# A change to a kernel

A Trainium2 kernel in raw Bass. Each change is traced through the code before it is run; then its result is given, and at the end why.

## The inputs

From the reference program:

~~~python
kernel_name = 'mk_perceiver_d1_seqx_r8_8b3013'
~~~

The reference program's inputs, by name, type and shape:

~~~text
x: float32 [16, 32, 128]
ctx_1024: float32 [16, 512, 128]
mask_1x1xSxS2_fk1: float32 [1, 1, 32, 512]
L0_xattn_wq_w: float32 [128, 128]
L0_xattn_wq_b: float32 [128]
L0_xattn_wk_w: float32 [128, 128]
L0_xattn_wk_b: float32 [128]
L0_xattn_wv_w: float32 [128, 128]
L0_xattn_wv_b: float32 [128]
L0_xattn_wo_w: float32 [128, 128]
L0_xattn_wo_b: float32 [128]
L0_attn_W_in: float32 [512, 128]
L0_attn_conv_w: float32 [256, 1, 4]
L0_attn_conv_b: float32 [256]
L0_attn_Wx: float32 [96, 256]
L0_attn_Wdt: float32 [256, 64]
L0_attn_bdt: float32 [256]
L0_attn_A_log: float32 [256, 16]
L0_attn_D: float32 [256]
L0_attn_conv_w_b: float32 [256, 1, 4]
L0_attn_conv_b_b: float32 [256]
L0_attn_Wx_b: float32 [96, 256]
L0_attn_Wdt_b: float32 [256, 64]
L0_attn_bdt_b: float32 [256]
L0_attn_A_b_log: float32 [256, 16]
L0_attn_D_b: float32 [256]
L0_attn_W_out: float32 [128, 256]
L0_ffn_gate_w: float32 [16, 128]
L0_ffn_ws_in: float32 [128, 128]
L0_ffn_vs_in: float32 [128, 128]
L0_ffn_ws_out: float32 [128, 128]
L0_ffn_e_win: float32 [16, 128, 64]
L0_ffn_e_vin: float32 [16, 128, 64]
L0_ffn_e_wout: float32 [16, 64, 128]
~~~

## The kernel

This version passes the check below. Parts that the changes do not touch are left out, as marked.

~~~python
from contextlib import ExitStack
import concourse.bass as bass
from concourse import mybir
F32 = mybir.dt.float32
BF16 = mybir.dt.bfloat16
ALU = mybir.AluOpType
ACT = mybir.ActivationFunctionType
AX = mybir.AxisListType
P = 128
EPS = 1e-5
NEG_BIG = -1e9
def perceiver_block(nc: bass.Bass, a: dict, out: bass.AP):
    B, S, D = a["x"].shape
    K = a["ctx_1024"].shape[1]
    T = B * S
    TT = T // P
    H = 16
    DH = D // H
    G = 4
    HG = H // G
    KC = K // P
    DI = a["L0_attn_W_in"].shape[0] // 2
    NH = DI // P
    N = a["L0_attn_A_log"].shape[1]
    R = a["L0_attn_Wdt"].shape[1]
    TAPS = a["L0_attn_conv_w"].shape[2]
    PAD = TAPS - 1
    E, _, HE = a["L0_ffn_e_win"].shape
    TOPK = 4
    EP = E * HE // P
    SCALE = float(DH) ** -0.5
    PAIRS = B // 2
    NP = N // 2
    DIRS = 2
    assert T == 512 and D == P and HG * S == P and K == 512 and 2 * N == 32
    with ExitStack() as ctx:
        def sb(name, shape, dt=F32):
# ... lines 38 to 44 stand in the diff
        pick = sb("pick", [P, 32])
        pick_bc = sb("pick_bc", [P, 2 * N, P], BF16)
        pick_ex = sb("pick_ex", [P, E, HE], BF16)
        earlier = sb("earlier", [P, E, E])
        wq = sb("wq", [P, D])
        wk = sb("wk", [P, D])
        wv = sb("wv", [P, D])
        wo = sb("wo", [P, D])
        bq = sb("bq", [P, 1])
        bk = sb("bk", [P, 1])
        bv = sb("bv", [P, D])
        bo = sb("bo", [P, D])
        mask_in = sb("mask_in", [P, K])
        mask_neg = sb("mask_neg", [P, KC, P])
        w_in_rows = sb("w_in_rows", [P, 2 * NH, D])
        w_in = sb("w_in", [P, 2 * NH, P])
        wx_rows = sb("wx_rows", [R + 2 * N, DIRS, DI])
        wx_dt = sb("wx_dt", [P, DIRS, NH, R])
# ... lines 63 to 68 stand in the diff
        conv_b = sb("conv_b", [P, DIRS, NH])
        bdt = sb("bdt", [P, DIRS, NH])
        a_log = sb("a_log", [P, DIRS, NH, N])
        a_exp = sb("a_exp", [P, DIRS, NH, N])
        a_neg = sb("a_neg", [P, DIRS, NH, N])
        d_skip = sb("d_skip", [P, DIRS, NH])
        gate_rows = sb("gate_rows", [E, D])
# ... lines 76 to 78 left out
        ws_out = sb("ws_out", [P, D])
        e_win = sb("e_win", [P, E, HE])
        e_vin = sb("e_vin", [P, E, HE])
        e_wout = sb("e_wout", [P, EP, D])
        x_rows = sb("x_rows", [P, TT, D])
        xb_rows = sb("xb_rows", [P, TT, D])
        x1_rows = sb("x1_rows", [P, TT, D])
        x2_rows = sb("x2_rows", [P, TT, D])
        y_rows = sb("y_rows", [P, TT, D])
        norm_rows = sb("norm_rows", [P, TT, D])
        norm_cols = sb("norm_cols", [P, T])
        stats = sb("stats", [P, TT, 6])
# ... lines 91 to 94 left out
        q_cols = sb("q_cols", [P, T])
        heads_cols = sb("heads_cols", [P, T])
# ... lines 97 to 99 left out
        ctx_rows_all, ctx_rows = two("ctx_rows", [KC, D])
        ctx_cols = sb("ctx_cols", [P, K])
        k_cols_all, k_cols = two("k_cols", [K])
        v_rows_all, v_rows = two("v_rows", [KC, D])
        q_block = [sb(f"q_block{u}", [P, H, S]) for u in range(2)]
        masked_all, masked = two("masked", [K])
        probs_all, probs = two("probs", [K])
        probs_t_all, probs_t = two("probs_t", [G, KC, P])
        neg_max = [sb(f"neg_max{u}", [P, G]) for u in range(2)]
        row_sum = [sb(f"row_sum{u}", [P, G]) for u in range(2)]
        row_inv = [sb(f"row_inv{u}", [P, G]) for u in range(2)]
        row_inv_wide = [sb(f"row_inv_wide{u}", [P, G, S]) for u in range(2)]
# ... lines 112 to 120 stand in the diff
        bc_rest = sb("bc_rest", [P, DIRS, T])
        bc_mid = sb("bc_mid", [P, DIRS, T], BF16)
        bc_low = sb("bc_low", [P, DIRS, T])
        sp_abs = sb("sp_abs", [P, DIRS, NH, T])
        sp_exp = sb("sp_exp", [P, DIRS, NH, T])
# ... lines 126 to 135 stand in the diff
        rank = sb("rank", [P, TT, E])
        kept = sb("kept", [P, TT, E])
        kept_sum = sb("kept_sum", [P, TT])
        kept_inv = sb("kept_inv", [P, TT])
        combine = sb("combine", [P, TT, E])
        comb_parts = sb("comb_parts", [P, T], BF16)
        comb_hi, comb_mid = (bc_mid[0:E, n, :] for n in range(2))
        comb_rest = bc_rest[0:E, :, :]
# ... lines 144 to 146 left out
        x_in, attn_w_in, mask_loaded, mamba_w_in, ffn_w_in = (
            sem(n) for n in ("x_in", "attn_w_in", "mask_loaded", "mamba_w_in", "ffn_w_in"))
        ctx_in = [sem("ctx_in0"), sem("ctx_in1")]
        out_written = sem("out_written")
        consts_step, ident_built, consts_built, pads_cleared, bo_added = (
            sem(n) for n in ("consts_step", "ident_built", "consts_built", "pads_cleared", "bo_added"))
        picks_spread, groupmask_built, mask_scaled, a_ready = (
            sem(n) for n in ("picks_spread", "groupmask_built", "mask_scaled", "a_ready"))
        dve_step, act_step = sem("dve_step"), sem("act_step")
        ln_moments, ln_rstd, ln_rows, ln_turned, ln_cols = (
            sem(n) for n in ("ln_moments", "ln_rstd", "ln_rows", "ln_turned", "ln_cols"))
        weights_turned, weights_kept = sem("weights_turned"), sem("weights_kept")
        q_projected, q_ready, q_blocked = sem("q_projected"), sem("q_ready"), sem("q_blocked")
        ctx_turned, ctx_kept, k_projected, k_ready, v_projected, v_ready = (
            sem(n) for n in ("ctx_turned", "ctx_kept", "k_projected", "k_ready", "v_projected", "v_ready"))
        scores_done, masked_ready, probs_ready, p_turned, pt_even, pt_odd = (
# ... lines 163 to 173 stand in the diff
        y_done, gated_ready, mamba_out, x2_ready = (
            sem(n) for n in ("y_done", "gated_ready", "mamba_out", "x2_ready"))
        gate_done, gates_ready, combine_ready, combine_turned, comb_split = (
            sem(n) for n in ("gate_done", "gates_ready", "combine_ready", "combine_turned", "comb_split"))
        h_done, h_act, h_mixed, h_ready, comb_spread, h_used, ffn_done, y_ready = (
            sem(n) for n in ("h_done", "h_act", "h_mixed", "h_ready", "comb_spread", "h_used", "ffn_done",
# ... lines 180 to 188 left out
        ATTN_LOADS, MAMBA_LOADS, FFN_LOADS = 8, 2 + 8 * DIRS, 7
        block = ctx.enter_context(nc.Block())
        @block.sync
        def _(sp):
            def load_ctx(b, u, late):
                if late:
                    sp.wait_ge(ctx_turned, b - 1)
                src = a["ctx_1024"][bass.ds(b, 1)].rearrange("o (p c) d -> (o p) c d", c=KC)
                sp.dma_start(ctx_rows[u][:, :, :], src).then_inc(ctx_in[u], 16)
# ... lines 198 to 202 left out
            sp.dma_start(w_in_rows[:, :, :], a["L0_attn_W_in"].rearrange("(c p) d -> p c d", p=P)).then_inc(mamba_w_in, 16)
            sp.dma_start(w_out_rows[:, :], a["L0_attn_W_out"]).then_inc(mamba_w_in, 16)
            for d, (cw, cb, wx, wd, bd, al, ds) in enumerate(MAMBA):
                sp.dma_start(wx_rows[:, d, :], a[wx]).then_inc(mamba_w_in, 16)
                sp.dma_start(wdt_rows[:, d, :, :], a[wd].rearrange("(h p) r -> p h r", p=P)).then_inc(mamba_w_in, 16)
                sp.dma_start(conv_w[:, d, :, :], a[cw].rearrange("(h p) o j -> p h (o j)", p=P)).then_inc(mamba_w_in, 16)
                sp.dma_start(a_log[:, d, :, :], a[al].rearrange("(h p) n -> p h n", p=P)).then_inc(mamba_w_in, 16)
                sp.dma_start(conv_b[:, d, :], halves(a[cb]), allow_slow_non_contiguous=True).then_inc(mamba_w_in, 16)
                sp.dma_start(bdt[:, d, :], halves(a[bd]), allow_slow_non_contiguous=True).then_inc(mamba_w_in, 16)
                sp.dma_start(d_skip[:, d, :], halves(a[ds]), allow_slow_non_contiguous=True).then_inc(mamba_w_in, 16)
                sp.dma_start(gate_rows[:, :], a["L0_ffn_gate_w"]).then_inc(mamba_w_in, 16) if d == 0 else \
                    sp.dma_start(ws_out[:, :], a["L0_ffn_ws_out"]).then_inc(mamba_w_in, 16)
            with sp.Fori(1, PAIRS) as i:
# ... lines 216 to 226 left out
        def _(pool):
            built = [0]
            def link(ins):
                built[0] += 1
                ins.then_inc(consts_step, 1)
                pool.wait_ge(consts_step, built[0])
# ... lines 233 to 235 left out
            link(pool.memset(ident[:, :], 0.0))
            where(ident[:, :], [[-1, P]], 0, 1, ALU.not_equal, 1.0).then_inc(ident_built, 1)
            link(pool.memset(headmask[:, :], 1.0))
            link(where(headmask[:, :], [[-DH, H]], 0, 1, ALU.is_ge, 0.0))
            link(where(headmask[:, :], [[DH, H]], DH - 1, -1, ALU.is_ge, 0.0))
            link(pool.memset(pick[:, :], 0.0))
            for part in range(3):
# ... lines 243 to 254 stand in the diff
                               bo[:, :].unsqueeze(1).to_broadcast([P, TT, D]), ALU.add).then_inc(bo_added, 1)
            def block_q(b, u, late):
                if late:
                    pool.wait_ge(scores_done, G * (b - 1))
                pool.tensor_tensor(q_block[u][:, :, :],
                                   q_cols[:, bass.ds(b * S, S)].unsqueeze(1).to_broadcast([P, H, S]),
                                   headmask[:, :].unsqueeze(2).to_broadcast([P, H, S]),
                                   ALU.mult).then_inc(q_blocked, 1)
# ... lines 263 to 271 stand in the diff
                to = bank[(2, 1, 5)[n]]
                pe.wait_ge(ln_rows, n + 1)
                for t in range(TT):
                    last = pe.transpose(to[:, t * P:(t + 1) * P], norm_rows[:, t, :], ident[:, :])
                last.then_inc(ln_turned, 1)
            def turn_ctx(b, u, i, late):
# ... lines 278 to 280 left out
                for c in range(KC):
                    last = pe.transpose(proj_bank[0][:, c * P:(c + 1) * P], ctx_rows[u][:, c, :], ident[:, :])
# ... lines 283 to 322 left out
            def turn_weights():
                pe.wait_ge(mamba_w_in, 16 * MAMBA_LOADS)
# ... lines 325 to 327 left out
                W = R + 2 * N
                for d in range(DIRS):
                    for h in range(NH):
                        at = (d * NH + h) * W
                        last = pe.transpose(bank[7][:, at:at + W], wx_rows[:, d, h * P:(h + 1) * P], ident[0:W, 0:W])
                last.then_inc(weights_turned, 1)
                pe.wait_ge(ln_cols, 1)
                for h in range(NH):
                    pe.transpose(bank[2][:, h * P:(h + 1) * P], w_out_rows[:, h * P:(h + 1) * P], ident[:, :])
                pe.transpose(bank[2][:, NH * P:NH * P + E], gate_rows[:, :], ident[0:E, 0:E]).then_inc(weights_turned, 1)
                pe.wait_ge(q_ready, 1)
                for d in range(DIRS):
                    for h in range(NH):
                        at = (d * NH + h) * P
# ... lines 342 to 347 left out
            pe.wait_ge(ln_cols, 1)
            pe.matmul(bank[3][:, :], wq[:, :], norm_cols[:, :], start=True, stop=True).then_inc(q_projected, 1)
# ... lines 350 to 354 left out
            def sequence(b, u, i, late, last_one, first=False):
# ... lines 356 to 366 left out
                if late or u:
                    attend(b - 1, 1 - u, late and not first)
# ... lines 369 to 373 left out
            sequence(1, 1, 0, True, False, first=True)
            with pe.Fori(1, PAIRS - 1) as i:
                for u in range(2):
                    sequence(2 * i + u, u, i, True, False)
            sequence(B - 2, 0, PAIRS - 1, True, False)
            sequence(B - 1, 1, PAIRS - 1, True, True)
            attend(B - 1, 1, True)
            pe.wait_ge(heads_ready, B + 1)
            for t in range(TT):
# ... lines 383 to 445 stand in the diff
            for t in range(TT):
                for h in range(NH):
                    last = pe.matmul(bank[4][:, t * P:(t + 1) * P], gated[:, h, t * P:(t + 1) * P], w_out[:, h, :],
                                     start=(h == 0), stop=(h == NH - 1))
            last.then_inc(mamba_out, 1)
            turn_norm(2)
            pe.wait_ge(ln_cols, 3)
            pe.wait_ge(x2_ready, 1)
            for t in range(TT):
                last = pe.matmul(bank[4][:, t * E:(t + 1) * E], norm_cols[:, t * P:(t + 1) * P], gate_w[:, :],
# ... lines 456 to 458 left out
            def hidden_in(j):
# ... lines 460 to 464 left out
                pe.matmul(bank[j % 2][:, :], win, norm_cols[:, :], start=True, stop=True)
                pe.matmul(bank[2 + j % 2][:, :], vin, norm_cols[:, :], start=True, stop=True).then_inc(h_done, 1)
# ... lines 467 to 471 left out
            def hidden_out(j, first, stop):
                pe.wait_ge(h_ready, j + 1)
                w = e_wout[:, j, :] if j < EP else ws_out[:, :]
                for t in range(TT):
                    last = pe.matmul(bank[5][:, t * P:(t + 1) * P], hidden[j % 2][:, t * P:(t + 1) * P], w,
                                     start=(first and t == 0), stop=stop, skip_group_check=True)
# ... lines 478 to 494 left out
        def _(act):
# ... lines 496 to 503 left out
            def inv_std(n):
                act.wait_ge(ln_moments, n + 1)
                act.activation(ln_var[:, :], moments[:, :, 1], ACT.Ln, bias=EPS).then_inc(act_step, 1)
                act.wait_ge(act_step, n + 1)
                act.activation(rstd[:, :], ln_var[:, :], ACT.Exp, scale=-0.5).then_inc(ln_rstd, 1)
            def keep_ctx(b, late):
# ... lines 510 to 512 left out
                act.copy(ctx_cols[:, :], proj_bank[0][:, :]).then_inc(ctx_kept, 1)
            def keep_k(b, u, late):
# ... lines 515 to 517 left out
                act.activation(k_cols[u][:, :], proj_bank[1][:, :], ACT.Identity, bias=bk[:, 0:1]).then_inc(k_ready, 1)
            def exponentials(b, u, g, late):
# ... lines 520 to 524 left out
                act.activation(probs[g % 2][:, :], masked[g % 2][:, :], ACT.Exp, bias=neg_max[u][:, g:g + 1],
                               scale=-1.0, accum_out=row_sum[u][:, g:g + 1]).then_inc(probs_ready, 1)
            def keep_pt(b, u, g, late):
# ... lines 528 to 530 left out
                act.copy(probs_t[u][:, g, :, :], turn_bank[0][:, :].rearrange("p (c m) -> p c m", c=KC)).then_inc(pt_even, 1)
# ... lines 532 to 536 left out
            act.copy(w_in[:, :, :], bank[6][:, :].rearrange("p (c m) -> p c m", m=P)).then_inc(weights_kept, 1)
            act.wait_ge(weights_turned, 2)
            W = R + 2 * N
            turned = bank[7][:, 0:DIRS * NH * W].rearrange("p (d h w) -> p d h w", d=DIRS, h=NH)
            act.copy(wx_dt[:, :, :, :], turned[:, :, :, 0:R]).then_inc(act_step, 1)
# ... lines 542 to 546 left out
            act.copy(w_out[:, :, :], bank[2][:, 0:NH * P].rearrange("p (h m) -> p h m", h=NH)).then_inc(act_step, 1)
            act.copy(gate_w[:, :], bank[2][:, NH * P:NH * P + E]).then_inc(weights_kept, 1)
            act.wait_ge(weights_turned, 4)
            act.copy(wdt[:, :, :, :], bank[3][0:R, :].rearrange("p (d h m) -> p d h m", d=DIRS, h=NH)).then_inc(weights_kept, 1)
            act.wait_ge(mamba_w_in, 16 * MAMBA_LOADS)
            act.activation(a_exp[:, :, :, :], a_log[:, :, :, :], ACT.Exp).then_inc(act_step, 1)
            act.wait_ge(act_step, 4)
            act.mul(a_neg[:, :, :, :], a_exp[:, :, :, :], -1.0).then_inc(a_ready, 1)
# ... lines 555 to 566 left out
            def second():
                for g in range(G):
                    act.wait_ge(masked_ready, G + g + 1)
                    act.wait_ge(p_turned, G + g - 1)
                    act.activation(probs[g % 2][:, :], masked[g % 2][:, :], ACT.Exp, bias=neg_max[1][:, g:g + 1],
                                   scale=-1.0, accum_out=row_sum[1][:, g:g + 1]).then_inc(probs_ready, 1)
# ... lines 573 to 579 left out
            second()
            with act.Fori(1, PAIRS - 1) as i:
                for u in range(2):
                    sequence(2 * i + u, u, True, False)
            sequence(B - 2, 0, True, False)
            sequence(B - 1, 1, True, True)
# ... lines 586 to 613 stand in the diff
                    act.wait_ge(sp_ready, DIRS * NH)
                    act.activation(sp_exp[:, d, h, :], sp_abs[:, d, h, :], ACT.Exp, scale=-1.0).then_inc(sp_ready, 1)
            for d in range(DIRS):
# ... lines 617 to 641 stand in the diff
                           ACT.Sigmoid).then_inc(gates_ready, 1)
            for j in range(EP + 1):
                act.wait_ge(h_done, j + 1)
                if j >= 2:
                    act.wait_ge(h_mixed, j - 1)
                act.activation(act_in[j % 2][:, :], bank[j % 2][:, :], ACT.Silu).then_inc(h_act, 1)
        @block.vector
        def _(dve):
            steps = [0]
            def link(ins):
                steps[0] += 1
                ins.then_inc(dve_step, 1)
                dve.wait_ge(dve_step, steps[0])
            def layer_norm(n, rows):
                if n:
                    dve.wait_ge(ln_turned, n)
                for t in range(TT):
                    last = dve.bn_stats(stats[:, t, :], rows[:, t, :])
                link(last)
                for t in range(TT):
                    last = dve.bn_aggr(moments[:, t, :], stats[:, t, :])
                last.then_inc(ln_moments, 1)
                dve.wait_ge(ln_moments, n + 1)
                link(dve.tensor_scalar(newton[:, 0, :], moments[:, :, 1], EPS, None, ALU.add))
                dve.wait_ge(ln_rstd, n + 1)
                link(dve.tensor_tensor(newton[:, 1, :], rstd[:, :], rstd[:, :], ALU.mult))
                link(dve.tensor_tensor(newton[:, 1, :], newton[:, 1, :], newton[:, 0, :], ALU.mult))
                link(dve.tensor_scalar(newton[:, 1, :], newton[:, 1, :], -0.5, 1.5, ALU.mult, ALU.add))
                link(dve.tensor_tensor(newton[:, 2, :], newton[:, 1, :], rstd[:, :], ALU.mult))
                for t in range(TT):
                    last = dve.tensor_scalar(norm_rows[:, t, :], rows[:, t, :], moments[:, t, 0:1],
# ... lines 673 to 679 stand in the diff
                    dve.wait_ge(probs_ready, G * b + g - 1)
                dve.memset(turnstile[g][:, :], 0.0)
                dve.tensor_tensor_reduce(masked[g % 2][:, :].rearrange("p (c m) -> p c m", c=KC),
                                         score_bank[g % 2][:, :].rearrange("p (c m) -> p c m", c=KC),
                                         mask_neg[:, :, :], -1.0, 3.0e38, ALU.add, ALU.min,
                                         neg_max[u][:, g:g + 1]).then_inc(masked_ready, 1)
            def keep_v(b, u, late):
# ... lines 687 to 689 left out
                dve.tensor_tensor(v_rows[u][:, :, :], proj_bank[0][:, :].rearrange("p (c d) -> p c d", c=KC),
                                  bv[:, :].unsqueeze(1).to_broadcast([P, KC, D]), ALU.add).then_inc(v_ready, 1)
# ... lines 692 to 701 left out
            def spread_sums(b, u):
                dve.wait_ge(own_step, 3 * b + 1)
                dve.tensor_copy(row_inv_wide[u][:, :, :],
                                row_inv[u][:, :].unsqueeze(2).to_broadcast([P, G, S])).then_inc(inv_ready, 1)
            def own_heads(b, u):
                dve.wait_ge(attended, b + 1)
                at = lambda lo: out_bank[u][:, lo:lo + P].rearrange("p (h s) -> p h s", h=HG)
                dve.tensor_tensor(own_inv[:, :, :], at(P),
                                  groupmask[:, :].unsqueeze(2).to_broadcast([P, HG, S]), ALU.mult).then_inc(own_step, 1)
                dve.wait_ge(own_step, 3 * b + 2)
                dve.tensor_tensor(own_out[:, :, :], at(0), own_inv[:, :, :], ALU.mult).then_inc(own_step, 1)
                dve.wait_ge(own_step, 3 * b + 3)
                dve.tensor_reduce(heads_cols[:, bass.ds(b * S, S)], own_out[:, :, :].rearrange("p h s -> p s h"),
                                  AX.X, ALU.add).then_inc(heads_ready, 1)
# ... lines 716 to 719 left out
            dve.tensor_scalar(q_cols[:, :], bank[3][:, :], bq[:, 0:1], SCALE, ALU.add, ALU.mult).then_inc(q_ready, 1)
            dve.wait_ge(consts_built, 1)
            dve.tensor_reduce(groupmask[:, :], headmask[:, :].rearrange("p (g h) -> p h g", g=G), AX.X,
                              ALU.add).then_inc(heads_ready, 1)
            dve.wait_ge(heads_ready, 1)
            dve.wait_ge(mask_loaded, 16 * HG)
            dve.tensor_scalar(mask_neg[:, :, :], mask_in[:, :].rearrange("p (m c) -> p c m", c=KC),
                              NEG_BIG, None, ALU.mult).then_inc(mask_scaled, 1)
            keep_v(0, 0, False)
            dve.wait_ge(mask_scaled, 1)
            def sequence(b, u, late, last_one, first=False):
# ... lines 731 to 733 left out
                keep_pt(b, u, 1, late and not first)
# ... lines 735 to 740 left out
                invert_sums(b, u, late and not first)
                spread_sums(b, u)
            sequence(0, 0, False, False)
            sequence(1, 1, True, False, first=True)
            with dve.Fori(1, PAIRS - 1) as i:
                for u in range(2):
                    sequence(2 * i + u, u, True, False)
            sequence(B - 2, 0, True, False)
            sequence(B - 1, 1, True, True)
            own_heads(B - 1, 1)
            dve.wait_ge(attn_out, 1)
            dve.wait_ge(bo_added, 1)
            link(dve.tensor_tensor(x1_rows[:, :, :], bank[0][:, :].rearrange("p (t d) -> p t d", t=TT),
# ... lines 754 to 782 stand in the diff
                dve.tensor_copy(bc_parts[d][64:96, :], bc_low[64:96, d, :]).then_inc(bc_split, 1)
            for d in range(DIRS):
# ... lines 785 to 830 stand in the diff
                with dve.Fori(1, NP) as i:
                    pair(d, N * d + 2 * i, True)
            dve.wait_ge(summed, 2 * N)
            dve.wait_ge(z_ready, NH)
            for h in range(NH):
                last = dve.tensor_tensor(gated[:, h, :], bank[6 + h][:, :], z_act[:, h, :], ALU.mult)
            last.then_inc(gated_ready, 1)
            dve.wait_ge(mamba_out, 1)
            dve.scalar_tensor_tensor(x2_rows[:, :, :], bank[4][:, :].rearrange("p (t d) -> p t d", t=TT), 0.5,
                                     x1_rows[:, :, :], ALU.mult, ALU.add).then_inc(x2_ready, 1)
# ... lines 841 to 843 left out
            for t in range(TT):
                mine = gates[:, t, :].unsqueeze(2).to_broadcast([P, E, E])
                other = gates[:, t, :].unsqueeze(1).to_broadcast([P, E, E])
# ... lines 847 to 849 left out
            link(dve.tensor_tensor(ties[:, :, :, :], ties[:, :, :, :],
                                   earlier[:, :, :].unsqueeze(1).to_broadcast([P, TT, E, E]), ALU.mult))
            link(dve.tensor_tensor(beats[:, :, :, :], beats[:, :, :, :], ties[:, :, :, :], ALU.add))
            link(dve.tensor_reduce(rank[:, :, :], beats[:, :, :, :], AX.X, ALU.add))
            link(dve.scalar_tensor_tensor(kept[:, :, :], rank[:, :, :], float(TOPK), gates[:, :, :], ALU.is_lt, ALU.mult))
            link(dve.tensor_reduce(kept_sum[:, :], kept[:, :, :], AX.X, ALU.add))
            link(dve.reciprocal(kept_inv[:, :], kept_sum[:, :]))
            dve.tensor_tensor(combine[:, :, :], kept[:, :, :],
                              kept_inv[:, :].unsqueeze(2).to_broadcast([P, TT, E]), ALU.mult).then_inc(combine_ready, 1)
# ... lines 859 to 868 left out
            for j in range(EP + 1):
# ... lines 870 to 872 left out
                to = mixed if j < EP else hidden
                ins = dve.tensor_tensor(to[j % 2][:, :], bank[2 + j % 2][:, :], act_in[j % 2][:, :], ALU.mult)
                if j < EP:
                    ins.then_inc(h_mixed, 1)
                    dve.wait_ge(h_mixed, j + 1)
                    dve.wait_ge(comb_spread, j + 1)
                    dve.tensor_tensor(hidden[j % 2][:, :], bank[6 + j % 2][:, :], mixed[j % 2][:, :],
                                      ALU.mult).then_inc(h_ready, 1)
                else:
                    ins.then_inc(h_ready, 1)
            dve.wait_ge(h_used, EP + 1)
            dve.tensor_tensor(y_rows[:, :, :], bank[5][:, :].rearrange("p (t d) -> p t d", t=TT), x2_rows[:, :, :],
                              ALU.add).then_inc(y_ready, 1)
# ... lines 886 to 906 left out
~~~

## The check

Each version is built for the chip and then run in the instruction-level simulator with its race detector on. The run must end, and the outputs must be finite and agree with the reference within bounds. A version can fail by a data race, a semaphore race, a deadlock, NaN or inf, wrong values, a read of memory that it has not written, or a refusal by the build. The simulator fills memory that was never written with NaN and refuses most reads of bytes that still belong to an earlier tile.

## Change 1, to the kernel above

~~~diff
--- before.py
+++ after.py
@@ -38,7 +38,8 @@
             return ctx.enter_context(nc.sbuf_tensor(name, shape, dt))
         def sem(name):
             return ctx.enter_context(nc.semaphore(name))
-        bank = [ctx.enter_context(nc.psum_tensor(f"bank{i}", [P, 512], F32)) for i in range(8)]
+        duo = [ctx.enter_context(nc.psum_tensor(f"duo{i}", [P, 2, 512], F32)) for i in range(4)]
+        bank = [duo[i // 2][:, i % 2, :] for i in range(8)]
         ident = sb("ident", [P, P])
         headmask = sb("headmask", [P, H])
         groupmask = sb("groupmask", [P, HG])
@@ -63,6 +64,8 @@
         wx_bc = sb("wx_bc", [P, DIRS, NH, 4, 2 * N])
         wdt_rows = sb("wdt_rows", [P, DIRS, NH, R])
         wdt = sb("wdt", [R, DIRS, NH, P])
+        w_conv_rows = sb("w_conv_rows", [P, DIRS, NH, TAPS, D])
+        w_conv = sb("w_conv", [P, DIRS, NH, TAPS, P])
         w_out_rows = sb("w_out_rows", [P, DI])
         w_out = sb("w_out", [P, NH, P])
         conv_w = sb("conv_w", [P, DIRS, NH, TAPS])
@@ -112,9 +115,9 @@
         turnstile = [sb(f"turnstile{s}", [P, 1]) for s in range(4)]
         own_inv = sb("own_inv", [P, HG, S])
         own_out = sb("own_out", [P, HG, S])
-        x_pad = sb("x_pad", [P, NH, B, S + 2 * PAD])
+        norm_pad = sb("norm_pad", [P, B, S + 2 * PAD])
+        zeros = sb("zeros", [P, NH * B])
         z_act = sb("z_act", [P, NH, T])
-        conv = sb("conv", [P, DIRS, NH, T])
         u_cols = sb("u_cols", [P, DIRS, NH, T])
         dt_low = sb("dt_low", [R, DIRS, T])
         bc_parts = [sb(f"bc_parts{d}", [P, T], BF16) for d in range(DIRS)]
@@ -126,10 +129,12 @@
         sp_ln = sb("sp_ln", [P, DIRS, NH, T])
         sp_pos = probs_t_all[:, 0].rearrange("p g c m -> p (g c m)").rearrange("p (d h t) -> p d h t", d=DIRS, h=NH)
         dt_cols = sb("dt_cols", [P, DIRS, NH, T])
-        dtu = conv
-        decay = [[sb(f"decay{d}_{u}", [P, NH * T]) for u in range(2)] for d in range(DIRS)]
+        dtu = sb("dtu", [P, DIRS, NH, T])
+        b_wide = [sb(f"b_wide{u}", [P, T]) for u in range(2)]
+        both = lambda t: t.rearrange("p (h t) -> p h t", h=NH)
         feed, state, read = ([t[:, u].rearrange("p h t -> p (h t)") for u in range(2)] for t in (sp_abs, sp_exp, sp_ln))
         skip, gated = (probs_t_all[:, 1, 2 * n:2 * n + 2].rearrange("p g c m -> p g (c m)") for n in range(2))
+        skip_parts = [both(feed[u]) for u in range(2)]
         gates = sb("gates", [P, TT, E])
         beats, ties = (t[:, :, :].rearrange("p u k -> p (u k)").rearrange("p (t e f) -> p t e f", t=TT, e=E)
                        for t in (masked_all, probs_all))
@@ -163,11 +168,13 @@
             sem(n) for n in ("scores_done", "masked_ready", "probs_ready", "p_turned", "pt_even", "pt_odd"))
         inv_ready, attended, own_step, heads_ready = (
             sem(n) for n in ("inv_ready", "attended", "own_step", "heads_ready"))
-        attn_out, x1_ready, xz_done, x_padded, z_ready, conv_done, u_ready = (
-            sem(n) for n in ("attn_out", "x1_ready", "xz_done", "x_padded", "z_ready", "conv_done", "u_ready"))
+        attn_out, z_done, z_ready, conv_done, u_ready = (
+            sem(n) for n in ("attn_out", "z_done", "z_ready", "conv_done", "u_ready"))
         xdbl_done, dt_low_kept, bc_split, dt_raw, sp_ready, pos_ready, dt_ready, dtu_ready = (
             sem(n) for n in ("xdbl_done", "dt_low_kept", "bc_split", "dt_raw", "sp_ready", "pos_ready",
                              "dt_ready", "dtu_ready"))
+        taps_in, conv_turned, conv_kept, skip_step, sp_summed, b_kept = (
+            sem(n) for n in ("taps_in", "conv_turned", "conv_kept", "skip_step", "sp_summed", "b_kept"))
         b_spread, c_spread, decayed, fed, scanned, was_read, summed, skip_ready = (
             sem(n) for n in ("b_spread", "c_spread", "decayed", "fed", "scanned", "was_read", "summed",
                              "skip_ready"))
@@ -243,12 +250,8 @@
                 link(where(pick[:, :], [[-1, 32]], -32 * part, 1, ALU.not_equal, 1.0))
             link(pool.memset(earlier[:, :, :], 1.0))
             where(earlier[:, :, :], [[1, E], [-1, E]], -1, 0, ALU.is_ge, 0.0).then_inc(consts_built, 1)
-            pool.memset(x_pad[:, :, :, :], 0.0).then_inc(pads_cleared, 1)
-            for d in range(DIRS):
-                first = 0 if d == 0 else S - 1
-                for u in range(2):
-                    t = decay[d][u][:, :].rearrange("p (b s) -> p b s", s=S)
-                    pool.memset(t[:, :, first:first + 1], 0.0).then_inc(pads_cleared, 1)
+            pool.memset(norm_pad[:, :, :], 0.0).then_inc(pads_cleared, 1)
+            pool.memset(zeros[:, :], 0.0).then_inc(pads_cleared, 1)
             pool.wait_ge(x_in, 16)
             pool.wait_ge(attn_w_in, 16 * ATTN_LOADS)
             pool.tensor_tensor(xb_rows[:, :, :], x_rows[:, :, :],
@@ -263,9 +266,39 @@
             pool.wait_ge(q_ready, 1)
             for u in range(2):
                 block_q(u, u, False)
+            pool.wait_ge(mamba_w_in, 16 * MAMBA_LOADS)
+            for d in range(DIRS):
+                for h in range(NH):
+                    pool.tensor_tensor(w_conv_rows[:, d, h, :, :],
+                                       w_in_rows[:, h, :].unsqueeze(1).to_broadcast([P, TAPS, D]),
+                                       conv_w[:, d, h, :].unsqueeze(2).to_broadcast([P, TAPS, D]),
+                                       ALU.mult).then_inc(taps_in, 1)
             with pool.Fori(1, PAIRS) as i:
                 for u in range(2):
                     block_q(2 * i + u, u, True)
+            for d in range(DIRS):
+                pool.wait_ge(u_ready, NH * (d + 1))
+                pool.tensor_tensor(skip_parts[d], u_cols[:, d, :, :],
+                                   d_skip[:, d, :].unsqueeze(2).to_broadcast([P, NH, T]), ALU.mult).then_inc(skip_step, 1)
+            pool.wait_ge(skip_step, DIRS)
+            pool.tensor_tensor(skip, skip_parts[0], skip_parts[1], ALU.add).then_inc(skip_ready, 1)
+            for d in range(DIRS):
+                pool.wait_ge(pos_ready, NH * (d + 1))
+                pool.wait_ge(sp_ready, 2 * DIRS * NH + (d + 1) * NH)
+                pool.tensor_tensor(sp_pos[:, d, :, :], sp_pos[:, d, :, :], sp_ln[:, d, :, :], ALU.add).then_inc(sp_summed, 1)
+            def feed_states(d, k, u, late):
+                pool.wait_ge(b_kept, k + 1)
+                if late:
+                    pool.wait_ge(scanned, k - 1)
+                pool.tensor_tensor(both(feed[u]), dtu[:, d, :, :],
+                                   b_wide[u][:, :].unsqueeze(1).to_broadcast([P, NH, T]), ALU.mult).then_inc(fed, 1)
+            for d in range(DIRS):
+                pool.wait_ge(dtu_ready, d + 1)
+                for u in range(2):
+                    feed_states(d, N * d + u, u, d == 1)
+                with pool.Fori(1, NP) as i:
+                    for u in range(2):
+                        feed_states(d, N * d + 2 * i + u, u, True)
         @block.tensor
         def _(pe):
             def turn_norm(n):
@@ -383,63 +416,84 @@
                 last = pe.matmul(bank[0][:, t * P:(t + 1) * P], heads_cols[:, t * P:(t + 1) * P], wo[:, :],
                                  start=True, stop=True)
             last.then_inc(attn_out, 1)
+            for n in range(DIRS * NH):
+                d, h = n // NH, n % NH
+                pe.wait_ge(taps_in, n + 1)
+                for j in range(TAPS):
+                    last = pe.transpose(bank[4 + n][:, j * P:(j + 1) * P], w_conv_rows[:, d, h, j, :], ident[:, :])
+                last.then_inc(conv_turned, 1)
             turn_norm(1)
             pe.wait_ge(ln_cols, 2)
-            for c in range(2 * NH):
-                pe.matmul(bank[2 + c][:, :], w_in[:, c, :], norm_cols[:, :], start=True, stop=True).then_inc(xz_done, 1)
-            for d in range(DIRS):
+            pe.wait_ge(conv_kept, DIRS * NH)
+            here = norm_pad[:, :, PAD:PAD + S]
+            for h in range(NH):
+                pe.matmul(bank[4 + h], w_in[:, NH + h, :], here, start=True, stop=True).then_inc(z_done, 1)
+            def convolve(d, h):
+                for back in range(TAPS):
+                    at = PAD - back if d == 0 else PAD + back
+                    last = pe.matmul(bank[2 * d + h], w_conv[:, d, h, PAD - back, :], norm_pad[:, :, at:at + S],
+                                     start=(back == 0), stop=(back == TAPS - 1))
+                last.then_inc(conv_done, 1)
+            def low_rank(d):
                 pe.wait_ge(u_ready, NH * (d + 1))
                 for h in range(NH):
                     last = pe.matmul(bank[6 + d][0:R, :], wx_dt[:, d, h, :], u_cols[:, d, h, :],
                                      start=(h == 0), stop=(h == NH - 1))
                 last.then_inc(xdbl_done, 1)
-                for h in range(NH):
-                    last = pe.matmul(bank[d][:, :], wx_bc[:, d, h, :, :], u_cols[:, d, h, :],
+                pe.wait_ge(z_ready, NH)
+                for h in range(NH):
+                    last = pe.matmul(bank[4 + d], wx_bc[:, d, h, :, :], u_cols[:, d, h, :],
                                      start=(h == 0), stop=(h == NH - 1))
                 last.then_inc(xdbl_done, 1)
+            def project_dt(d):
                 pe.wait_ge(dt_low_kept, d + 1)
                 for h in range(NH):
-                    if d == 0:
-                        pe.wait_ge(x_padded, h + 1)
-                    else:
-                        pe.wait_ge(z_ready, h + 1)
-                    pe.matmul(bank[2 + d * NH + h][:, :], wdt[:, d, h, :], dt_low[:, d, :],
+                    pe.matmul(bank[2 * d + h], wdt[:, d, h, :], dt_low[:, d, :],
                               start=True, stop=True).then_inc(dt_raw, 1)
+            convolve(0, 0)
+            convolve(0, 1)
+            convolve(1, 0)
+            low_rank(0)
+            convolve(1, 1)
+            project_dt(0)
+            low_rank(1)
+            project_dt(1)
             pe.wait_ge(skip_ready, 1)
+            pe.wait_ge(dt_low_kept, DIRS)
             for h in range(NH):
-                pe.matmul(bank[6 + h][:, :], ident[:, :], skip[:, h, :], start=True, stop=False)
-            def spread(d, n, k, u, late):
-                if late:
-                    pe.wait_ge(fed, k - 1)
-                pe.matmul(bank[u][:, :], pick_bc[:, bass.ds(n, 1), :].rearrange("p o m -> p (o m)"),
+                pe.matmul(bank[6 + h], ident[:, :], skip[:, h, :], start=True, stop=False)
+            def spread_b(d, n, k):
+                pe.wait_ge(b_kept, k)
+                pe.matmul(bank[4], pick_bc[:, bass.ds(n, 1), :].rearrange("p o m -> p (o m)"),
                           bc_parts[d][:, :], start=True, stop=True).then_inc(b_spread, 1)
-                if late:
-                    pe.wait_ge(was_read, k - 1)
-                pe.matmul(bank[2 + u][:, :], pick_bc[:, bass.ds(n + N, 1), :].rearrange("p o m -> p (o m)"),
+            def spread_c(d, n, k):
+                pe.wait_ge(was_read, k)
+                pe.matmul(bank[5], pick_bc[:, bass.ds(n + N, 1), :].rearrange("p o m -> p (o m)"),
                           bc_parts[d][:, :], start=True, stop=True).then_inc(c_spread, 1)
             def add_up(k, u, stop):
                 pe.wait_ge(was_read, k + 1)
                 for h in range(NH):
-                    last = pe.matmul(bank[6 + h][:, :], ident[:, :], read[u][:, h * T:(h + 1) * T],
+                    last = pe.matmul(bank[6 + h], ident[:, :], read[u][:, h * T:(h + 1) * T],
                                      start=False, stop=stop)
                 last.then_inc(summed, 1)
+            pe.wait_ge(picks_spread, 2)
             pe.wait_ge(bc_split, DIRS)
-            pe.wait_ge(pos_ready, DIRS * NH)
-            pe.wait_ge(sp_ready, DIRS * NH)
-            pe.wait_ge(picks_spread, 2)
-            for u in range(2):
-                spread(0, u, u, u, False)
+            pe.matmul(bank[4], pick_bc[:, 0, :], bc_parts[0][:, :], start=True, stop=True).then_inc(b_spread, 1)
+            pe.matmul(bank[5], pick_bc[:, N, :], bc_parts[0][:, :], start=True, stop=True).then_inc(c_spread, 1)
+            spread_b(0, 1, 1)
+            def unit(k, u, d_b, n_b, d_c, n_c):
+                spread_b(d_b, n_b, k + 2)
+                spread_c(d_c, n_c, k + 1)
+                add_up(k, u, False)
             with pe.Fori(0, NP - 1) as i:
                 for u in range(2):
-                    spread(0, 2 * i + 2 + u, 2 * i + 2 + u, u, True)
-                    add_up(2 * i + u, u, False)
-            for u in range(2):
-                spread(1, u, N + u, u, True)
-                add_up(N - 2 + u, u, False)
+                    unit(2 * i + u, u, 0, 2 * i + u + 2, 0, 2 * i + u + 1)
+            unit(N - 2, 0, 1, 0, 0, N - 1)
+            unit(N - 1, 1, 1, 1, 1, 0)
             with pe.Fori(0, NP - 1) as i:
                 for u in range(2):
-                    spread(1, 2 * i + 2 + u, N + 2 * i + 2 + u, u, True)
-                    add_up(N + 2 * i + u, u, False)
+                    unit(N + 2 * i + u, u, 1, 2 * i + u + 2, 1, 2 * i + u + 1)
+            spread_c(1, N - 1, 2 * N - 1)
             for u in range(2):
                 add_up(2 * N - 2 + u, u, u == 1)
             pe.wait_ge(gated_ready, 1)
@@ -586,28 +640,32 @@
             act.wait_ge(consts_built, 1)
             act.copy(pick_bc[:, :, :], pick[:, :].unsqueeze(2).to_broadcast([P, 2 * N, P])).then_inc(picks_spread, 1)
             act.copy(pick_ex[:, :, :], pick[:, 0:E].unsqueeze(2).to_broadcast([P, E, HE])).then_inc(picks_spread, 1)
+            for n in range(DIRS * NH):
+                act.wait_ge(conv_turned, n + 1)
+                act.copy(w_conv[:, n // NH, n % NH, :, :], bank[4 + n].rearrange("p (j m) -> p j m", j=TAPS)).then_inc(conv_kept, 1)
+            def keep_dt_low(d):
+                act.wait_ge(xdbl_done, 2 * d + 1)
+                act.copy(dt_low[:, d, :], bank[6 + d][0:R, :]).then_inc(dt_low_kept, 1)
             inv_std_steps = 5
             act.wait_ge(ln_moments, 2)
             act.activation(ln_var[:, :], moments[:, :, 1], ACT.Ln, bias=EPS).then_inc(act_step, 1)
             act.wait_ge(act_step, inv_std_steps)
             act.activation(rstd[:, :], ln_var[:, :], ACT.Exp, scale=-0.5).then_inc(ln_rstd, 1)
-            act.wait_ge(pads_cleared, 1 + 2 * DIRS)
             for h in range(NH):
-                act.wait_ge(xz_done, h + 1)
-                act.copy(x_pad[:, h, :, PAD:PAD + S], bank[2 + h][:, :].rearrange("p (b s) -> p b s", s=S)).then_inc(x_padded, 1)
-            for h in range(NH):
-                act.wait_ge(xz_done, NH + h + 1)
-                act.activation(z_act[:, h, :], bank[2 + NH + h][:, :], ACT.Silu).then_inc(z_ready, 1)
+                act.wait_ge(z_done, h + 1)
+                act.activation(z_act[:, h, :], bank[4 + h], ACT.Silu).then_inc(z_ready, 1)
             for d in range(DIRS):
                 for h in range(NH):
                     act.wait_ge(conv_done, d * NH + h + 1)
-                    act.activation(u_cols[:, d, h, :], conv[:, d, h, :], ACT.Silu).then_inc(u_ready, 1)
-                act.wait_ge(xdbl_done, 2 * d + 1)
-                act.copy(dt_low[:, d, :], bank[6 + d][0:R, :]).then_inc(dt_low_kept, 1)
+                    act.activation(u_cols[:, d, h, :], bank[2 * d + h], ACT.Silu,
+                                   bias=conv_b[:, d, h:h + 1]).then_inc(u_ready, 1)
+                    if h == 0 and d == 1:
+                        keep_dt_low(0)
+            keep_dt_low(1)
             for d in range(DIRS):
                 for h in range(NH):
                     act.wait_ge(dt_raw, d * NH + h + 1)
-                    act.activation(sp_abs[:, d, h, :], bank[2 + d * NH + h][:, :], ACT.Abs,
+                    act.activation(sp_abs[:, d, h, :], bank[2 * d + h], ACT.Abs,
                                    bias=bdt[:, d, h:h + 1]).then_inc(sp_ready, 1)
             for d in range(DIRS):
                 for h in range(NH):
@@ -617,25 +675,47 @@
                 for h in range(NH):
                     act.wait_ge(sp_ready, DIRS * NH + d * NH + h + 1)
                     act.activation(sp_ln[:, d, h, :], sp_exp[:, d, h, :], ACT.Ln, bias=1.0).then_inc(sp_ready, 1)
+            steps_of = lambda t: t.rearrange("p (b s) -> p b s", s=S)
+            def no_decay(d, k, u, late):
+                if late:
+                    act.wait_ge(scanned, k - 1)
+                first = 0 if d == 0 else S - 1
+                act.copy(duo[u][:, :, :].rearrange("p h (b s) -> p (h b) s", s=S)[:, :, first:first + 1],
+                         zeros[:, :].unsqueeze(2)).then_inc(act_step, 1)
             def decays(d, n, k, u, late):
                 if late:
                     act.wait_ge(scanned, k - 1)
-                for h in range(NH):
-                    steps = slice(1, S) if d == 0 else slice(0, S - 1)
-                    src = dt_cols[:, d, h, :].rearrange("p (b s) -> p b s", s=S)[:, :, steps]
-                    dst = decay[d][u][:, h * T:(h + 1) * T].rearrange("p (b s) -> p b s", s=S)[:, :, steps]
-                    act.activation(dst, src, ACT.Exp, scale=a_neg[:, d, h, bass.ds(n, 1)]).then_inc(decayed, 1)
+                steps = slice(1, S) if d == 0 else slice(0, S - 1)
+                for h in range(NH):
+                    act.activation(steps_of(duo[u][:, h, :])[:, :, steps], steps_of(dt_cols[:, d, h, :])[:, :, steps],
+                                   ACT.Exp, scale=a_neg[:, d, h, bass.ds(n, 1)]).then_inc(decayed, 1)
+            def keep_b(k, u, late):
+                act.wait_ge(b_spread, k + 1)
+                if late:
+                    act.wait_ge(fed, k - 1)
+                act.copy(b_wide[u][:, :], bank[4]).then_inc(b_kept, 1)
             act.wait_ge(a_ready, 1)
-            for d in range(DIRS):
+            act.wait_ge(pads_cleared, 2)
+            act.wait_ge(pos_ready, DIRS * NH)
+            keep_b(0, 0, False)
+            for d in range(DIRS):
+                for u in range(2):
+                    no_decay(d, N * d + u, u, d == 1)
                 act.wait_ge(dt_ready, d + 1)
                 for u in range(2):
                     decays(d, u, N * d + u, u, d == 1)
-                with act.Fori(1, NP) as i:
+                    keep_b(N * d + u + 1, 1 - u, d == 1 or u == 1)
+                with act.Fori(1, NP - 1 + d * 0) as i:
                     for u in range(2):
                         decays(d, 2 * i + u, N * d + 2 * i + u, u, True)
+                        keep_b(N * d + 2 * i + u + 1, 1 - u, True)
+                for u in range(2):
+                    decays(d, N - 2 + u, N * d + N - 2 + u, u, True)
+                    if d == 0 or u == 0:
+                        keep_b(N * d + N - 2 + u + 1, 1 - u, True)
             act.wait_ge(ln_moments, 3)
             act.activation(ln_var[:, :], moments[:, :, 1], ACT.Ln, bias=EPS).then_inc(act_step, 1)
-            act.wait_ge(act_step, inv_std_steps + 1)
+            act.wait_ge(act_step, inv_std_steps + 2 * DIRS + 1)
             act.activation(rstd[:, :], ln_var[:, :], ACT.Exp, scale=-0.5).then_inc(ln_rstd, 1)
             act.wait_ge(gate_done, 1)
             act.activation(gates[:, :, :], bank[4][:, 0:TT * E].rearrange("p (t e) -> p t e", e=E),
@@ -673,7 +753,10 @@
                                              newton[:, 2, t:t + 1], ALU.subtract, ALU.mult)
                 last.then_inc(ln_rows, 1)
                 dve.wait_ge(ln_turned, n + 1)
-                dve.tensor_copy(norm_cols[:, :], bank[(2, 1, 5)[n]][:, :]).then_inc(ln_cols, 1)
+                if n == 1:
+                    dve.wait_ge(pads_cleared, 2)
+                to = norm_pad[:, :, PAD:PAD + S] if n == 1 else norm_cols[:, :].rearrange("p (b s) -> p b s", s=S)
+                dve.tensor_copy(to, bank[(2, 1, 5)[n]][:, :].rearrange("p (b s) -> p b s", s=S)).then_inc(ln_cols, 1)
             def mask_scores(b, u, g, late):
                 dve.wait_ge(scores_done, G * b + g + 1)
                 if late or g >= 2:
@@ -754,29 +837,9 @@
                                    xb_rows[:, :, :], ALU.add))
             layer_norm(1, x1_rows)
             for d in range(DIRS):
-                for h in range(NH):
-                    dve.wait_ge(x_padded, h + 1)
-                    acc = conv[:, d, h, :].rearrange("p (b s) -> p b s", s=S)
-                    w = lambda j: conv_w[:, d, h, j:j + 1]
-                    link(dve.tensor_scalar(acc, x_pad[:, h, :, PAD:PAD + S], w(PAD), conv_b[:, d, h:h + 1],
-                                           ALU.mult, ALU.add))
-                    for back in range(1, TAPS):
-                        at = PAD - back if d == 0 else PAD + back
-                        ins = dve.scalar_tensor_tensor(acc, x_pad[:, h, :, at:at + S], w(PAD - back), acc,
-                                                       ALU.mult, ALU.add)
-                        if back < TAPS - 1:
-                            link(ins)
-                    ins.then_inc(conv_done, 1)
-            dve.wait_ge(u_ready, DIRS * NH)
-            for h in range(NH):
-                link(dve.tensor_scalar(skip[:, h, :], u_cols[:, 0, h, :], d_skip[:, 0, h:h + 1], None, ALU.mult))
-                link(dve.scalar_tensor_tensor(skip[:, h, :], u_cols[:, 1, h, :], d_skip[:, 1, h:h + 1],
-                                              skip[:, h, :], ALU.mult, ALU.add))
-            dve.tensor_copy(stats[:, 0, 0:1], skip[:, 0, 0:1]).then_inc(skip_ready, 1)
-            for d in range(DIRS):
                 dve.wait_ge(xdbl_done, 2 * d + 2)
-                link(dve.tensor_copy(bc_parts[d][:, :], bank[d][:, :]))
-                link(dve.tensor_tensor(bc_rest[:, d, :], bank[d][:, :], bc_parts[d][:, :], ALU.subtract))
+                link(dve.tensor_copy(bc_parts[d][:, :], bank[4 + d]))
+                link(dve.tensor_tensor(bc_rest[:, d, :], bank[4 + d], bc_parts[d][:, :], ALU.subtract))
                 link(dve.tensor_copy(bc_mid[:, d, :], bc_rest[:, d, :]))
                 link(dve.tensor_tensor(bc_low[:, d, :], bc_rest[:, d, :], bc_mid[:, d, :], ALU.subtract))
                 dve.tensor_copy(bc_parts[d][32:64, :], bc_mid[32:64, d, :])
@@ -785,46 +848,34 @@
                 for h in range(NH):
                     dve.wait_ge(dt_raw, d * NH + h + 1)
                     dve.wait_ge(sp_ready, d * NH + h + 1)
-                    dve.tensor_scalar(sp_pos[:, d, h, :], bank[2 + d * NH + h][:, :], bdt[:, d, h:h + 1], 0.0,
+                    dve.tensor_scalar(sp_pos[:, d, h, :], bank[2 * d + h], bdt[:, d, h:h + 1], 0.0,
                                       ALU.add, ALU.max).then_inc(pos_ready, 1)
             for d in range(DIRS):
                 dve.wait_ge(sp_ready, DIRS * NH + (d + 1) * NH)
                 link(dve.tensor_scalar(dt_cols[:, d, :, :], sp_exp[:, d, :, :], 1.0, -1.0, ALU.add, ALU.add))
                 link(dve.tensor_tensor(dt_cols[:, d, :, :], sp_exp[:, d, :, :], dt_cols[:, d, :, :], ALU.subtract))
-                dve.wait_ge(sp_ready, 2 * DIRS * NH + (d + 1) * NH)
-                link(dve.tensor_tensor(dt_cols[:, d, :, :], dt_cols[:, d, :, :], sp_ln[:, d, :, :], ALU.add))
-                dve.wait_ge(pos_ready, DIRS * NH)
+                dve.wait_ge(sp_summed, d + 1)
                 dve.tensor_tensor(dt_cols[:, d, :, :], dt_cols[:, d, :, :], sp_pos[:, d, :, :], ALU.add).then_inc(dt_ready, 1)
                 dve.wait_ge(dt_ready, d + 1)
-                link(dve.tensor_tensor(dtu[:, d, :, :], dt_cols[:, d, :, :], u_cols[:, d, :, :], ALU.mult))
-            both = lambda t: t.rearrange("p (h t) -> p h t", h=NH)
+                dve.tensor_tensor(dtu[:, d, :, :], dt_cols[:, d, :, :], u_cols[:, d, :, :], ALU.mult).then_inc(dtu_ready, 1)
             ends = lambda t, d: t[:, :] if d == 0 else t[:, ::-1]
-            def feed_states(d, k, u, late):
-                dve.wait_ge(b_spread, k + 1)
-                if late:
-                    dve.wait_ge(scanned, k - 1)
-                dve.tensor_tensor(both(feed[u][:, :]), dtu[:, d, :, :],
-                                  bank[u][:, :].unsqueeze(1).to_broadcast([P, NH, T]), ALU.mult).then_inc(fed, 1)
             def scan(d, k, u, late):
                 dve.wait_ge(decayed, NH * (k + 1))
                 dve.wait_ge(fed, k + 1)
                 if late:
                     dve.wait_ge(was_read, k - 1)
-                dve.tensor_tensor_scan(ends(state[u], d), ends(decay[d][u], d), ends(feed[u], d), 0.0,
+                dve.tensor_tensor_scan(ends(state[u], d), ends(duo[u][:, :, :].rearrange("p h t -> p (h t)"), d), ends(feed[u], d), 0.0,
                                        ALU.mult, ALU.add).then_inc(scanned, 1)
             def read_states(d, k, u, late):
                 dve.wait_ge(c_spread, k + 1)
                 dve.wait_ge(scanned, k + 1)
                 if late:
                     dve.wait_ge(summed, k - 1)
-                dve.tensor_tensor(both(read[u][:, :]), both(state[u][:, :]),
-                                  bank[2 + u][:, :].unsqueeze(1).to_broadcast([P, NH, T]), ALU.mult).then_inc(was_read, 1)
+                dve.tensor_tensor(both(read[u]), both(state[u]),
+                                  bank[5].unsqueeze(1).to_broadcast([P, NH, T]), ALU.mult).then_inc(was_read, 1)
             def pair(d, k, late):
                 for u in range(2):
-                    feed_states(d, k + u, u, late)
-                for u in range(2):
                     scan(d, k + u, u, late)
-                for u in range(2):
                     read_states(d, k + u, u, late)
             for d in range(DIRS):
                 pair(d, N * d, d == 1)
~~~

### Trace

1. The diff, hunk by hunk.
 - PSUM becomes four `duo` tensors of [P, 2, 512], and `bank[i]` is a view of half of one.
 - `w_conv_rows` and `w_conv` are new. `x_pad`, `conv` and `decay` go; `norm_pad`, `zeros`, `dtu` and `b_wide` arrive. `skip_parts` is a view of `feed`.
 - Semaphores: `xz_done`, `x_padded` and `x1_ready` go; `z_done`, `taps_in`, `conv_turned`, `conv_kept`, `skip_step`, `sp_summed` and `b_kept` arrive.
 - Pool gets the tap products, the skip term, the `sp_pos` sum and the feeds.
 - PE gets the transposes into banks 4 to 7, the convolutions into banks 0 to 3, z into 4 and 5, and the b/c spreads through banks 4 and 5.
 - ACT gets `keep_dt_low`, `no_decay`, decays into PSUM, and `keep_b`.
 - DVE writes norm 1 into `norm_pad` and loses the convolution, skip and feeds.

2. Sizes. 2N = 32 gives N = 16 and NP = 8. HG*S = 128 with HG = 4 gives S = 32, B = 16. `bank[6 + h]` holds two halves, so NH = 2. SBUF gains about 30.5 KiB per partition (taking TAPS = 4) and loses about 28.75 KiB, so growth is near 2 KiB. The four duos are 4 KiB each, 16 KiB of PSUM, and each bank view starts on a 2 KiB boundary, so one matmul still targets one bank.

3. Tap weights. Pool waits `mamba_w_in` at its full count, then multiplies row channels of `w_in_rows[:, h]` by `conv_w`. PE waits `taps_in, n + 1` and transposes into `bank[4 + n]`; ACT waits `conv_turned, n + 1` and copies. Could attention readers still be on banks 4 to 7? PE has already passed `heads_ready, B + 1`, which follows the last `own_heads` and hence everything it consumed. No trouble is seen there.

4. Convolution. `convolve` uses taps PAD - back at PAD -/+ back, the same pairing as the removed DVE loop, and the bias moves into Silu. Zero pads of the normalised input give zero pads of x, as the projection has no bias. DVE waits `pads_cleared, 2` before filling `norm_pad`. Banks 0, 1 and 3 were last read by DVE before `ln_cols` 2; bank 2 was last read by ACT before `conv_kept`. These orders hold.

5. Does the new PE/ACT interleave block? PE: conv(0,0), (0,1), (1,0), `low_rank(0)`, conv(1,1), `project_dt(0)`, `low_rank(1)`, `project_dt(1)`. ACT: Silu three times, `keep_dt_low(0)` at `xdbl_done` 1, Silu(1,1), `keep_dt_low(1)` at `xdbl_done` 3. `low_rank(0)` needs `u_ready` 2 and `z_ready` 2, both earlier on ACT. Every wait has an earlier producer.

6. The state loop.
 - First trips: `keep_b(0)`, then decays(0), `keep_b(1)`, decays(1), `keep_b(2)` waiting `fed` 1, when feed 0 has finished with `b_wide[0]`.
 - Middle: `act.Fori(1, NP - 1)` runs i = 1 to 6; at i = 6, u = 1 it keeps b for k = 14.
 - The tail of d = 0 keeps 15 and 16; d = 1 keeps 17 to 31. The total is 32 = 2N.
 - PE unit(k) spreads b for k + 2 at `b_kept` k + 2, and c for k + 1 at `was_read` k + 1; the last c is k = 31. Parities agree because N is even.
 - `no_decay(1, 17)` waits `scanned` 16, whose feed used `keep_b(15)`, already issued. No cycle appears.
 - ACT writes `duo[u]` only once `scanned` reaches k - 1, so scan k - 2 has left those banks.

7. `act_step`: four `no_decay` increments lie between the second and third norms, and the wait becomes `inv_std_steps + 2 * DIRS + 1` = 10. This matches. Pool operands are all SBUF views, which respects the Trainium skill's PSUM page: GpSimd cannot touch PSUM.

8. The skip term's storage. `skip_parts = [both(feed[u]) ...]`, and `feed` comes from `sp_abs`: `feed[u]` is `sp_abs[:, u]`. So Pool's `pool.tensor_tensor(skip_parts[d], u_cols[:, d, :, :], ...)` writes all of `sp_abs[:, d]`, after `u_ready` 2 for d = 0 and `u_ready` 4 for d = 1. Then, at `skip_step` 2, Pool reads both halves and raises `skip_ready`. Who else writes `sp_abs`, and when?

9. ACT writes it in `act.activation(sp_abs[:, d, h, :], bank[2 * d + h], ACT.Abs, ...)`, gated by `act.wait_ge(dt_raw, d * NH + h + 1)`. Does `dt_raw` 1 imply that Pool has finished? It comes from `project_dt(0)`, whose only wait is `dt_low_kept, 1`. Before it PE has waited for `taps_in`, `ln_rows`, `ln_cols`, `conv_kept`, `u_ready` 2 and `z_ready`. `taps_in` is a Pool increment, but of the tap products, ahead of the skip work. PE's `pe.wait_ge(skip_ready, 1)` comes only after `project_dt(1)`, so it gates no `dt_raw` increment.

10. Could ACT be held through another route? From Silu(0,0) to the first Abs it waits on `conv_done`, `xdbl_done` and `dt_raw`, all PE increments. None of PE's waits there reaches `skip_step` or `skip_ready`. The hunk shows this ACT stretch unbroken, so no unseen wait sits there. The four Abs writes can therefore meet Pool's writes of `skip_parts` and its add that reads them. For d = 1 Pool starts only at `u_ready` 4, and the Abs of that half follows a few PE and ACT instructions later; for d = 0 the add also follows that point. The accesses are unordered on every schedule.

11. Related places. The other direction is loose too: a late Pool product could overwrite |dt| before `sp_exp` reads it. Pool's later `feed_states` into the same bytes waits `dtu_ready`, which follows the Exp readers, so that reuse is covered.

12. Weighing. Counts, banks and parities close. The unclosed fault is `sp_abs`, shared by Pool's skip products and ACT's Abs with no semaphore between them. A race detector is expected to report it; wrong values would be a consequence at most. The forecast is a data race.

Verdict before the run: it fails with a data race (chance of passing: 4 in 100).

### Result

The version failed with a data race.

~~~text
RaceCondition: Single-core race (core 0)
WRITE(sp_abs) without proper synchronization with prior op READ(sp_abs) which is Pool instruction #42, but this WRITE is only synchronized with Pool instructions through #39.
Prior Instruction I-191 :  PL TensorTensor wait:S[skip_step]>=2 out=[dt.float32@probs_t_set+2048:[[4096, 128], [1, 1024]]] in=[dt.float32@sp_abs_set:[[2048, 128], [1, 1024]], dt.float32@sp_abs_set+1024:[[2048, 128], [1, 1024]]] op=AluOpType.add  update:S[skip_ready]++1
Current Instruction I-1327 : ACT Activation wait:S[dt_raw]>=1 out=[dt.float32@sp_abs_set:[[2048, 128], [1, 512]]] in=[dt.float32@duo0_set:[[1024, 128], [1, 512]], dt.float32@bdt_set:[[4, 128], [1, 1]], 1, 0] func=ActivationFunctionType.Abs  update:S[sp_ready]++1
~~~

## Trying a fix

Steps 8 to 10 found it. Pool #42 is the add into `skip`, reading both halves of `sp_abs`; ACT's Abs waits only `dt_raw` 1, which orders it through Pool #39, the last tap product. ACT must wait for `skip_ready` before its first Abs.

~~~diff
--- before.py
+++ after.py
@@ -663,4 +663,5 @@
                         keep_dt_low(0)
             keep_dt_low(1)
+            act.wait_ge(skip_ready, 1)
             for d in range(DIRS):
                 for h in range(NH):
~~~

`skip_ready` 1 follows the add, which itself waited for both products, so all three Pool accesses precede every Abs. Pool needs only `u_ready` 4 here, and ACT has issued all four Silus, so no cycle forms. The semaphore has one increment, and PE's wait on it stays valid. Later feeds remain covered by `dtu_ready`. The remaining risk is a second fault that this race hid in the state loop; its counts and bank reuse appear closed. Chance of passing: 87 in 100.

The patched version passed the check.

The pass bears out the wait, and the check found no second fault; nothing was run on a chip. The wait cures the fault, the late product of step 11 included. ACT's Abs can no longer overlap Pool's skip work; storage of its own for `skip_parts` would keep that overlap. One slip: #39 is not "the last tap product". The loop's `block_q` calls stand between the tap products and the skip products, so #39 is a `block_q` product.

## Why change 1 failed

The rule comes from the message: a write must be ordered after the prior read of the same bytes. A wait on the last reader's semaphore orders only what follows it, so `pe.wait_ge(skip_ready, 1)` after `project_dt(1)` protects no Abs. The earlier passing kernel formed `skip` on DVE without using `sp_abs`, so these bytes had no Pool reader.

A run on a chip could give wrong values: the Trainium skill's architecture page says engines run in parallel and synchronize only through semaphores, so an early Abs would replace skip terms. Not run.

The trace in hindsight. Step 8 found the shared storage, and steps 9 and 10 decided it by following `dt_raw` back to its PE waits. Recounted: growth is 30.5 - 28.75 = 1.75 KiB, the kept b's total 32, and the last `act_step` wait is 10. The result settles the doubt of step 10 about another route from Pool to the first Abs. Step 11's reverse hazard, a late product overwriting |dt| before Exp, was not printed by the run; it rests on the same aliasing, and in the patched version both products precede the first Abs.

To carry over. When a change moves work to another engine and parks its temporaries in a reused buffer, trace each later writer's wait back and confirm that it passes through the temporary's last reader. A wait on that reader's semaphore placed after the writer's trigger does not order the two.
